# A change to a kernel

A Trainium2 kernel in raw Bass. Each change is traced through the code before it is run; then its result is given, and at the end why.

## The inputs

From the reference program:

~~~python
kernel_name = 'mk_decoder_preln_d2_seqx_r8_4ebad8'
~~~

The reference program's inputs, by name, type and shape:

~~~text
x: float32 [2, 512, 128]
ctx_1024: float32 [2, 154, 128]
mask_BxS_bf1: bool [2, 512]
mask_1x1xSxS2_bk1: bool [1, 1, 512, 154]
L0_attn_wq: float32 [128, 128]
L0_attn_bq: float32 [128]
L0_attn_wk: float32 [128, 128]
L0_attn_bk: float32 [128]
L0_attn_wv: float32 [128, 128]
L0_attn_bv: float32 [128]
L0_attn_wo: float32 [128, 128]
L0_attn_bo: float32 [128]
L0_xattn_sWq: float32 [4, 128, 512]
L0_xattn_sWk: float32 [4, 128, 512]
L0_xattn_sWv: float32 [4, 128, 512]
L0_xattn_sWo: float32 [4, 512, 128]
L0_xattn_sbo: float32 [4, 128]
L0_xattn_sg: float32 [4, 128]
L0_xattn_cWq: float32 [4, 128, 512]
L0_xattn_cWk: float32 [4, 128, 512]
L0_xattn_cWv: float32 [4, 128, 512]
L0_xattn_cWo: float32 [4, 512, 128]
L0_xattn_cbo: float32 [4, 128]
L0_xattn_cg: float32 [4, 128]
L0_xattn_fW1: float32 [4, 128, 512]
L0_xattn_fb1: float32 [4, 512]
L0_xattn_fW2: float32 [4, 512, 128]
L0_xattn_fb2: float32 [4, 128]
L0_xattn_fg: float32 [4, 128]
L0_xattn_g_out: float32 [128]
L0_ffn_Wr: float32 [128, 8]
L0_ffn_br: float32 [8]
L0_ffn_W1: float32 [8, 128, 512]
L0_ffn_b1: float32 [8, 512]
L0_ffn_W2: float32 [8, 512, 128]
L0_ffn_b2: float32 [8, 128]
L1_attn_W_q: float32 [128, 128]
L1_attn_b_q: float32 [128]
L1_attn_W_k: float32 [128, 128]
L1_attn_b_k: float32 [128]
L1_attn_W_v: float32 [128, 128]
L1_attn_b_v: float32 [128]
L1_attn_W_a: float32 [128, 128]
L1_attn_b_a: float32 [128]
L1_xattn_Wq: float32 [128, 128]
L1_xattn_bq: float32 [128]
L1_xattn_Wk: float32 [128, 128]
L1_xattn_bk: float32 [128]
L1_xattn_Wv: float32 [128, 128]
L1_xattn_bv: float32 [128]
L1_xattn_Wo: float32 [128, 128]
L1_xattn_bo: float32 [128]
L1_ffn_gate_w: float32 [8, 128]
L1_ffn_w_up: float32 [8, 384, 128]
L1_ffn_w_down: float32 [8, 128, 192]
L1_ffn_sg_gate: float32 [192, 128]
L1_ffn_sg_up: float32 [192, 128]
L1_ffn_sg_down: float32 [128, 192]
~~~

## The kernel

This version passes the check below. Parts that the changes do not touch are left out, as marked.

~~~python
import concourse.bass as bass
from concourse import mybir
from contextlib import ExitStack
F32 = mybir.dt.float32
BF16 = mybir.dt.bfloat16
F32R = mybir.dt.float32r
U8 = mybir.dt.uint8
ALU = mybir.AluOpType
ACT = mybir.ActivationFunctionType
AX = mybir.AxisListType
P = 128
B, S, D = 2, 512, 128
NT = B * S
TB = S // P
TILES = B * TB
# ... lines 16 to 18 left out
LAYERS, HEADS, DH = 4, 8, 64
PAIRS = HEADS // 2
INNER = HEADS * DH
FF, FCH = 512, 512 // P
# ... lines 23 to 28 left out
SCALE = DH ** -0.5
# ... lines 30 to 32 left out
LAYER = dict(
    var_ready=6, rstd_ready=6, normed=6, hT_full=6, hT_ready=6, y_free=6,
# ... lines 35 to 39 left out
    out_full=6, y_ready=6, up_full=8, up_ready=8,
    w_self=80, w_sout=16, w_cross=80, w_cout=16, w_ff1=16, w_ff2=16, w_small=32, dve_step=72,
# ... lines 42 to 58 left out
class Seen:
    def __init__(self):
        self.n, self.turn, self.per = {}, None, {}
    def at(self, sem, n):
        per = self.per.get(sem.name, 0) if self.turn is not None else 0
        return n + self.turn * per if per else n
    def now(self, sem):
        return self.at(sem, self.n[sem.name])
    def expect(self, sem, k=1):
        self.n[sem.name] = self.n.get(sem.name, 0) + k
        return self.n[sem.name]
    def next(self, sem, k=1):
        return self.at(sem, self.expect(sem, k))
# ... lines 72 to 80 left out
def decoder(nc, a, out):
    ctx = ExitStack()
    with ctx:
# ... lines 84 to 90 left out
        nx = sb("nx", [P, TILES, D])
# ... lines 92 to 111 left out
        rec = nx[:, TB:TILES, :].rearrange("p t d -> p (t d)")
# ... lines 113 to 122 left out
        cv = sb("cv", [P, INNER]); co = sb("co", [P, PAIRS, D])
        f1 = sb("f1", [P, FF]); f2 = sb("f2", [P, FCH, D])
        lcol = sb("lcol", [P, 3 + FCH])
# ... lines 126 to 183 left out
        gdn.append(co[0:HP, 0:2, :])
        GS = probs[0:HP, 0, :, :].rearrange("p (b c) n -> p b c n", b=B)
        GA = probs[0:HP, 1, :, :].rearrange("p (b c) n -> p b c n", b=B)
        class q:
            const = sem("const")
# ... lines 189 to 207 left out
            normed = sem("normed")
            hT_full = sem("hT_full")
            hT_ready = sem("hT_ready")
# ... lines 211 to 245 left out
            y_ready = sem("y_ready")
            up_full = sem("up_full")
            up_ready = sem("up_ready")
# ... lines 249 to 301 left out
            dve_step = sem("dve_step")
# ... lines 303 to 311 left out
        def _(sp):
# ... lines 313 to 329 left out
            def load_small(l):
                sp.dma_start(lcol[:, :], a["lcol"][l]).then_inc(q.w_small, 16)
# ... lines 332 to 340 left out
            def load_cout(l):
                sp.dma_start(co[:, :, :], a["cWo"][l].rearrange("(c p) n -> p c n", p=P)).then_inc(q.w_cout, 16)
# ... lines 343 to 367 left out
            with sp.Fori(0, LAYERS - 1) as l:
                see.enter(l, LAYER)
# ... lines 370 to 373 left out
                wait_alone(q.y_ready, see.at(q.y_ready, B))
# ... lines 375 to 379 left out
                wait_alone(q.y_ready, see.at(q.y_ready, 2 * B))
                load_cout(l + 1)
                wait_alone(q.up_ready, see.at(q.up_ready, B * FCH))
                wait_alone(q.y_free, see.at(q.y_free, 3 * B))
                load_small(l + 1)
                wait_alone(q.y_ready, see.at(q.y_ready, 3 * B))
                load_ff(l + 1)
                see.leave(LAYERS - 1)
            see.enter(LAYERS - 1, LAYER)
# ... lines 389 to 391 left out
            sp.wait_ge(q.y_ready, LAYERS * LAYER["y_ready"])
# ... lines 393 to 441 left out
        def _(pool):
            see = Seen()
            g = nc.gpsimd
            g.memset(ident[:, :], 0.0)
            g.memset(triu[:, :], 1.0)
            g.memset(ones64[:, :], 1.0)
            g.memset(neghalf[:, :], -0.5)
            g.memset(ones[:, :], 1.0).then_inc(q.pool_step, 1)
            pool.wait_ge(q.pool_step, see.next(q.pool_step))
            g.affine_select(out=ident[:, :], in_=ident[:, :], compare_op=ALU.not_equal, fill=1.0, base=0,
                            pattern=[[-1, P]], channel_multiplier=1).then_inc(q.pool_step, 1)
            g.affine_select(out=once64[:, :], in_=ones64[:, :], compare_op=ALU.is_ge, fill=0.0, base=-(P - C2),
                            pattern=[[0, DH]], channel_multiplier=1).then_inc(q.const, 1)
            g.affine_select(out=triu[:, :], in_=triu[:, :], compare_op=ALU.is_ge, fill=0.0, base=0,
                            pattern=[[1, P]], channel_multiplier=-1).then_inc(q.const, 1)
            pool.wait_ge(q.pool_step, see.next(q.pool_step))
            g.tensor_copy(identb[:, :], ident[:, :]).then_inc(q.const, 1)
            def power():
                pool.wait_ge(q.var_ready, see.next(q.var_ready))
                b = (see.n["var_ready"] - 1) % B
                g.tensor_tensor(rstd[:, b * TB:(b + 1) * TB], var[:, b * TB:(b + 1) * TB],
                                neghalf[:, 0:TB], ALU.pow).then_inc(q.rstd_ready, 1)
            def add_bias(k, b):
                pool.wait_ge(q.normed, see.next(q.normed))
                if b == 0:
                    pool.wait_ge(q.w_small, see.now(q.w_small))
                v = y[:, b * TB:(b + 1) * TB, :]
                g.tensor_tensor(v, v, lrow[:, k:k + 1, :].broadcast_to([P, TB, D]), ALU.add).then_inc(q.y_free, 1)
            def rope_sum(w):
                pool.wait_ge(q.roped, see.next(q.roped))
                r = rot[:, (see.n["roped"] - 1) % 2]
                g.tensor_tensor(r[:, 0, 0:w], r[:, 0, 0:w], r[:, 1, 0:w], ALU.add).then_inc(q.rope_ready, 1)
            def sum_tile(u, k):
                to = acc[:, u % 2, :, :]
                pool.wait_ge(q.probs_ready, see.at(q.probs_ready, 2 * (u * TB + k + 1)))
                if k == 1 and u >= 2:
                    pool.wait_ge(q.den_full, see.at(q.den_full, u - 1))
                if k > 1:
                    pool.wait_ge(q.summed, see.now(q.summed))
# ... lines 481 to 500 stand in the diff
                    for k in range(1, TB):
                        sum_tile(u, k)
                power()
                for k in range(1, TB):
                    sum_tile(5, k)
                add_bias(1, 0)
                for k in range(1, TB):
                    rope_sum(B * C)
                    sum_tile(6, k)
                rope_sum(B * C)
                for _ in range(2):
                    rope_sum(S)
                power()
                rope_sum(S)
# ... lines 515 to 523 stand in the diff
            g.memset(QA[:, :], 0.0).then_inc(q.kst_one, 1)
            pool.wait_ge(q.kst_one, 1)
            g.memset(Kst[DH:P, :, :], 0.0).then_inc(q.kst_one, 1)
            pool.wait_ge(q.kst_one, 2)
            g.memset(Kst[0:DH, :, :], 1.0).then_inc(q.kst_one, 1)
            norm_powers()
        @block.vector
        def _(dve):
            see = Seen()
            v = nc.vector
            def link(ins):
                ins.then_inc(q.dve_step, 1)
                dve.wait_ge(q.dve_step, see.next(q.dve_step))
            def alone():
                if see.turn is not None:
                    dve.sem_inc(q.dve_passed, 1)
            def norm_stats(b, src, rms):
                ts = range(b * TB, (b + 1) * TB)
                w = slice(b * TB, (b + 1) * TB)
                for t in ts:
                    ins = v.bn_stats(stats[:, t, :], src[:, t, :])
                link(ins)
                alone()
                for t in ts:
                    ins = v.bn_aggr(mv[:, t, :], stats[:, t, :])
                link(ins)
                if rms:
                    link(v.tensor_tensor(var[:, w], mv[:, w, 0], mv[:, w, 0], ALU.mult))
                    link(v.tensor_tensor(var[:, w], var[:, w], mv[:, w, 1], ALU.add))
                    v.tensor_scalar(var[:, w], var[:, w], 1.0e-16, None, ALU.max).then_inc(q.var_ready, 1)
                else:
                    v.tensor_scalar(var[:, w], mv[:, w, 1], 1.0e-5, None, ALU.add).then_inc(q.var_ready, 1)
            def norm_scale(b, src, dst, rms, last=q.normed):
                dve.wait_ge(q.rstd_ready, see.next(q.rstd_ready))
                for t in range(b * TB, (b + 1) * TB):
                    if rms:
                        ins = v.tensor_scalar(dst[:, t, :], src[:, t, :], rstd[:, t:t + 1], None, ALU.mult)
                    else:
                        ins = v.tensor_scalar(dst[:, t, :], src[:, t, :], mv[:, t, 0:1], rstd[:, t:t + 1],
                                              ALU.subtract, ALU.mult)
                ins.then_inc(last, 1)
            def norm(src, dst, rms=False, last=q.normed):
                for b in range(B):
                    norm_stats(b, src, rms)
                for b in range(B):
                    norm_scale(b, src, dst, rms, last)
# ... lines 570 to 574 left out
            def linear_attention():
                for b in range(B):
                    w = slice(b * S, (b + 1) * S)
                    for k in range(2):
# ... lines 579 to 581 left out
                        v.tensor_scalar(elu[:, k, 1, :], src[:, :], col, 0.0, ALU.add, ALU.max).then_inc(q.dve_step, 1)
                        see.expect(q.dve_step)
# ... lines 584 to 602 left out
            def rope(w, batches, first=None):
                see.expect(q.proj_full)
                dve.wait_ge(q.proj_full, see.now(q.proj_full))
                n = see.n["proj_full"] - 1
                if first is None:
# ... lines 608 to 626 left out
            def maximum_self(u, i):
# ... lines 628 to 633 left out
                see.expect(q.max_done)
            def maximum_cross(u, i):
# ... lines 636 to 640 left out
                see.expect(q.max_done)
            def shifts(first, heads, done, ready, clamp=None):
                dve.wait_ge(done, see.now(done))
                to, m = shift[:, :, 0:heads], mx[:, :, first:first + heads]
                if clamp is None:
# ... lines 646 to 653 left out
            def normalise(u, tiles):
                b, j = u // PAIRS, u % PAIRS
                see.expect(q.weighed, tiles)
                if direct(b, j, tiles):
                    dve.wait_ge(q.weighed, see.now(q.weighed))
                else:
                    dve.wait_ge(q.den_full, see.next(q.den_full))
                i = 4 + 2 * (j % 2)
                n = see.expect(q.heads_ready) - 1
                if n:
                    dve.wait_ge(q.heads_ready, see.at(q.heads_ready, n))
                link(v.reciprocal(rec, bank[i + 1][:, :]))
                v.tensor_tensor(AT[:, j, b * S:(b + 1) * S], bank[i][:, :], rec, ALU.mult).then_inc(q.heads_ready, 1)
            def residual(b):
                dve.wait_ge(q.out_full, see.next(q.out_full))
                dve.wait_ge(q.y_free, see.next(q.y_free))
                w = y[:, b * TB:(b + 1) * TB, :]
                v.tensor_tensor(w, bank[6 + b][:, :].rearrange("p (t d) -> p t d", d=D), w, ALU.add).then_inc(q.y_ready, 1)
                see.expect(q.y_ready)
            def pair_shifts(u):
                shifts(u % PAIRS * 2, 2, q.max_done, q.shift_ready)
            def pair_shifts_turned(u):
                shifts_turned(4, u % 2, q.shiftT_full, q.shiftT_ready, bank[0])
            def begin_cross(u, k):
                def keys(j):
                    rope(B * C, True, 0)
                def keys_low(j):
                    lows(KHLc, j, slice(0, B * C))
                if (u, k) == (4, TB - 1):
                    dve.wait_ge(q.y_ready, see.now(q.y_ready))
                    norm_stats(0, y, True)
                elif (u, k) == (5, 2):
                    norm_scale(0, y, nx, True)
                elif (u, k) == (6, 0):
                    keys(0)
                elif (u, k) == (6, 1):
                    keys(1)
                elif (u, k) == (6, 2):
                    keys_low(0)
                    keys(2)
                elif (u, k) == (6, 3):
                    keys_low(1)
                elif (u, k) == (7, 0):
                    keys(3)
# ... lines 698 to 703 stand in the diff
                        if k == TURN[tiles] and u + 1 < UNITS:
                            pair_shifts_turned(u + 1)
                        if u == PAIRS and k == CONTRACT[tiles]:
                            residual(0)
                        if tiles == 2 and k == 0 and u:
                            normalise(u - 1, tiles)
                        if u + 2 < UNITS:
                            for i in quota(tiles, k):
# ... lines 712 to 724 stand in the diff
                    if n:
                        lows(*units[n - 1])
                for h in range(HEADS):
                    if h == 6:
                        pair_shifts_turned(0)
                    for i in (2 * h, 2 * h + 1):
                        maximum_self(h // PAIRS, i % HEADS)
                    if h % PAIRS == PAIRS - 1:
                        pair_shifts(h // PAIRS)
                    rope(S, False)
                    lows(*units[2 * PAIRS + h - 1])
                lows(*units[-1])
                attend(maximum_self, TB)
                units = [(QHL, j, slice(b * S, (b + 1) * S)) for b in range(B) for j in range(PAIRS)]
                rope(S, False)
                rope(S, False)
                lows(*units[0])
                residual(1)
                dve.wait_ge(q.y_ready, see.now(q.y_ready))
                norm_stats(1, y, True)
                rope(S, False)
                lows(*units[1])
                norm_scale(1, y, nx, True)
                for n in range(PAIRS - 1, 2 * PAIRS):
                    if n == 2 * PAIRS - 1:
                        pair_shifts_turned(0)
                    if n >= PAIRS:
                        for i in range(2):
                            maximum_cross(n // 2 - 2, n % 2 * 2 + i)
                        if n % 2:
                            pair_shifts(n // 2 - 2)
                    rope(S, False)
                    lows(*units[n - 1])
                lows(*units[-1])
# ... lines 759 to 768 stand in the diff
                t4 = tri8[:, :, :].unsqueeze(1).broadcast_to([P, TILES, E, E])
                link(v.tensor_tensor(cmp1, a4, b4, ALU.is_gt))
                link(v.tensor_tensor(cmp2, a4, b4, ALU.is_equal))
                link(v.tensor_tensor(cmp2, cmp2, t4, ALU.mult))
                link(v.tensor_tensor(cmp1, cmp1, cmp2, ALU.add))
                link(v.tensor_reduce(cnt, cmp1, AX.X, ALU.add))
                link(v.tensor_tensor(cmp1, cmp1, a4, ALU.mult))
                link(v.tensor_reduce(csum, cmp1, AX.X, ALU.add))
            def softmax_of(src):
                link(v.tensor_reduce(row, src, AX.X, ALU.max))
                v.tensor_tensor(centred, src, row.unsqueeze(2).broadcast_to([P, TILES, E]),
                                ALU.subtract).then_inc(q.route_min, 1)
                dve.wait_ge(q.route_exp, see.next(q.route_exp))
            def share(t, src):
                link(v.tensor_reduce(row, src, AX.X, ALU.add))
                link(v.reciprocal(row, row))
                return v.tensor_tensor(t, src, row.unsqueeze(2).broadcast_to([P, TILES, E]), ALU.mult)
            def route0():
                dve.wait_ge(q.router_full, see.next(q.router_full))
                v.tensor_copy(logits, bank[0][:, 0:TILES * E].rearrange("p (t e) -> p t e", e=E)).then_inc(q.logits_read, 1)
                dve.wait_ge(q.logits_read, see.next(q.logits_read))
                softmax_of(logits)
                link(share(ex, ex))
                rank(ex)
                link(v.tensor_scalar(csum, csum, 0.8, None, ALU.is_lt))
                link(v.tensor_scalar(cnt, cnt, 1.5, None, ALU.is_lt))
                link(v.tensor_tensor(keep, csum, cnt, ALU.max))
                v.tensor_tensor(gate0, ex, keep, ALU.mult).then_inc(q.gate_ready, 1)
                for b in range(B):
                    dve.wait_ge(q.gateT_full, see.next(q.gateT_full))
                    v.tensor_copy(gateT[:, b * S:(b + 1) * S], bank[1 + b][0:E, :]).then_inc(q.gateT_ready, 1)
            def route1():
                dve.wait_ge(q.router_full, see.next(q.router_full))
                v.tensor_copy(logits, bank[0][:, 0:TILES * E].rearrange("p (t e) -> p t e", e=E)).then_inc(q.logits_read, 1)
                dve.wait_ge(q.logits_read, see.next(q.logits_read))
                rank(logits)
                softmax_of(logits)
                link(v.tensor_scalar(cnt, cnt, 2.5, None, ALU.is_lt))
                link(v.tensor_tensor(ex, ex, cnt, ALU.mult))
                link(share(gate1, ex))
            def gated(full, ready, gate, e):
                for b in range(B):
                    dve.wait_ge(full, see.next(full))
                    for t in range(TB):
                        w = x[:, b * TB + t, :]
                        sc = 1.0 if gate is None else gate[:, b * TB + t, bass.ds(e, 1)]
# ... lines 815 to 817 left out
                    see.expect(ready)
                    dve.wait_ge(ready, see.now(ready))
# ... lines 820 to 852 left out
            def split(dst, src, bias, scale, n):
                f = SPL[:, 0:n]
                link(v.tensor_scalar(f, src, bias, scale, ALU.add, ALU.mult))
# ... lines 856 to 859 left out
            def last_attention():
# ... lines 861 to 876 left out
                def maximum(i):
# ... lines 878 to 882 left out
                    see.expect(q.xm_done)
# ... lines 884 to 893 left out
                def xresidual(b):
# ... lines 895 to 897 left out
                    see.expect(q.x_ready)
# ... lines 899 to 901 left out
                shifts_turned(2 * H1, 0, q.xshT_full, q.xshT_ready, bank[0])
                for b in range(B):
                    for u in range(H1 // 2):
                        if b and u == 0:
                            divide(H1 // 4 - 1)
                        if b and u == 2:
                            xresidual(0)
                        if u >= 3 and u % 2:
                            divide((u - 3) // 2)
                        if b == 0 and u < len(XQUOTA):
                            for i in range(sum(XQUOTA[:u]), sum(XQUOTA[:u + 1])):
                                maximum(i)
                            if u == len(XQUOTA) - 1:
                                shifts(0, H1, q.xm_done, q.xsh_ready, GUARD)
                        if b == 0 and u == XTURN:
                            shifts_turned(2 * H1, 1, q.xshT_full, q.xshT_ready, bank[0])
                divide(H1 // 4 - 1)
                xresidual(1)
                dve.wait_ge(q.x_ready, see.now(q.x_ready))
            def glu_products():
                for b in range(B):
                    for c in range(2):
                        dve.wait_ge(q.glu_act, see.next(q.glu_act))
                        dve.wait_ge(q.glu_up_full, see.next(q.glu_up_full))
                        v.tensor_tensor(GA[:, b, c, :], GS[:, b, c, :], bank[2 * c + 1][0:HP, :],
                                        ALU.mult).then_inc(q.glu_ready, 1)
            see.expect(q.const, CONSTS)
            dve.wait_ge(q.x_in, see.next(q.x_in, 16))
            dve.wait_ge(q.const, see.now(q.const))
            norm(x, nx)
            masks()
            dve.wait_ge(q.ctx_full, see.next(q.ctx_full))
            v.tensor_copy(ctxT[:, :], bank[2][:, 0:B * C]).then_inc(q.ctx_ready, 1)
            dve.wait_ge(q.maskT_full, see.next(q.maskT_full))
            v.tensor_copy(maskT[:, :, :], bank[3][:, :].bitcast(BF16).rearrange("p (a c) -> p a c", a=2)).then_inc(q.maskT_ready, 1)
            dve.wait_ge(q.small_in, see.next(q.small_in, 144))
            dve.wait_ge(q.w_early, see.next(q.w_early, 32))
            linear_attention()
# ... lines 940 to 951 stand in the diff
                link(v.tensor_tensor(x[:, w, :], x[:, w, :], nx[:, w, :], ALU.add))
            norm(x, nx)
            route0()
            for b in range(B):
                dve.wait_ge(q.bias_full, see.next(q.bias_full))
                w = slice(b * TB, (b + 1) * TB)
                v.tensor_tensor(x[:, w, :], bank[6 + b][:, :].rearrange("p (t d) -> p t d", d=D), x[:, w, :],
                                ALU.add).then_inc(q.x_ready, 1)
                dve.wait_ge(q.x_ready, see.next(q.x_ready))
            with dve.Fori(0, E // 2) as i:
                see.enter(i, EXPERTS0)
                for k in range(2):
                    gated(q.moe_down_full, q.moe_x_ready, gate0, i * 2 + k)
                see.leave(E // 2)
            norm(x, nx)
            decayed()
            norm(x, nx)
            last_attention()
            norm(x, nx)
            route1()
            with dve.Fori(0, E // 2) as i:
                see.enter(i, EXPERTS1)
                for k in range(2):
                    glu_products()
                    gated(q.glu_down_full, q.glu_x_ready, gate1, i * 2 + k)
                see.leave(E // 2)
            glu_products()
            gated(q.glu_down_full, q.glu_x_ready, None, 0)
        @block.scalar
        def _(act):
            see = Seen()
            c = nc.scalar
            def input_of(b, i, gamma):
                act.wait_ge(q.hT_full, see.next(q.hT_full))
                c.activation(hT[:, b * S:(b + 1) * S], bank[i][:, :], ACT.Copy, scale=gamma).then_inc(q.hT_ready, 1)
            def inputs(gamma=1.0):
                for b in range(B):
                    input_of(b, 6 + b, gamma)
# ... lines 990 to 999 left out
            def begin_cross(u, k):
                s = u * TB + k - (6 * TB + 2)
                if 0 <= s < PAIRS:
                    high(KHLc, s, slice(0, B * C))
                elif s == PAIRS:
                    cross_values(0)
                elif s == PAIRS + 1:
                    cross_values(1)
            def cross_values(t):
                values(Vc[:, t, :], t % 2, once64[:, 0:1] if t % 2 else 1.0)
            def exps(tiles, masked):
                for u in range(B * PAIRS * tiles):
# ... lines 1012 to 1015 left out
                            act.wait_ge(q.summed, see.at(q.summed, (TB - 1) * pair + max(k, 1)))
                    for e in range(2):
                        act.wait_ge(q.scores_full, see.next(q.scores_full))
                        t = u // (PAIRS * tiles) * TB + u % tiles
                        bias = maskcol[:, t:t + 1] if masked else 0.0
                        c.activation(ring[:, 2 * (u % 4) + e, :], bank[2 + e][:, :], ACT.Exp,
                                     bias=bias, scale=SCALE).then_inc(q.probs_ready, 1)
                    see.expect(q.weighed)
                    if tiles == TB:
                        begin_cross(u // TB, u % TB)
            see.expect(q.const, CONSTS)
            inputs()
            for b in range(B):
                for k in range(2):
                    act.wait_ge(q.lin_min, see.next(q.lin_min))
                    c.activation(elu[:, k, 0, :], elu[:, k, 0, :], ACT.Exp).then_inc(q.lin_exp, 1)
            for b in range(B):
                act.wait_ge(q.gelu_full, see.next(q.gelu_full))
                c.activation(g0[:, b * S:(b + 1) * S], bank[6 + b][:, :], ACT.Gelu_apprx_tanh).then_inc(q.gelu_ready, 1)
            act.wait_ge(q.mask_ready, see.next(q.mask_ready))
            act.wait_ge(q.const, see.now(q.const))
            with act.Fori(0, LAYERS) as l:
                see.enter(l, LAYER)
                act.wait_ge(q.w_small, see.next(q.w_small, 32))
                inputs(lcol[:, 0:1])
                for b in range(B):
                    for n in range(2 * PAIRS):
                        high(QHL if n // PAIRS else KHL, n % PAIRS, slice(b * S, (b + 1) * S))
                        if b:
                            values(Vs[:, n, :], 6 + n % 2)
                exps(TB, True)
                for t in (2, 3):
                    cross_values(t)
                input_of(0, 0, lcol[:, 1:2])
                for j in range(PAIRS - 1):
                    high(QHL, j, slice(0, S))
                input_of(1, 1, lcol[:, 1:2])
                high(QHL, PAIRS - 1, slice(0, S))
# ... lines 1054 to 1061 stand in the diff
                                     bias=lcol[:, 3 + k:4 + k]).then_inc(q.up_ready, 1)
                see.leave(LAYERS)
            inputs()
            act.wait_ge(q.route_min, see.next(q.route_min))
            c.activation(ex, centred, ACT.Exp).then_inc(q.route_exp, 1)
            with act.Fori(0, E // 2) as i:
                see.enter(i, EXPERTS0)
                for k in range(2):
                    w = (q.w_expert0, q.w_expert1)[k]
                    act.wait_ge(w, see.next(w, 48))
                    for b in range(B):
                        for j in range(F0CH):
                            act.wait_ge(q.moe_up_full, see.next(q.moe_up_full))
                            c.activation(probs[:, b, j, :], bank[2 + j][:, :], ACT.Relu,
                                         bias=eb1[k][:, j:j + 1]).then_inc(q.moe_up_ready, 1)
                see.leave(E // 2)
            inputs()
            for b in range(B):
                w = slice(b * S, (b + 1) * S)
                act.wait_ge(q.decay_full, see.next(q.decay_full))
                c.activation(AG[:, w], bank[3][:, :], ACT.Sigmoid, bias=cols[:, 5:6]).then_inc(q.act_step, 1)
                act.wait_ge(q.act_step, see.next(q.act_step))
                c.activation(AG[:, w], AG[:, w], ACT.Copy, bias=1.0e-6).then_inc(q.act_step, 1)
                act.wait_ge(q.act_step, see.next(q.act_step))
                c.activation(LG[:, w], AG[:, w], ACT.Ln).then_inc(q.log_ready, 1)
                act.wait_ge(q.sums_ready, see.next(q.sums_ready))
                c.activation(EX[:, w], CS[:, w], ACT.Exp).then_inc(q.decay_ready, 1)
            inputs()
            def turned_copy():
                act.wait_ge(q.xo_full, see.next(q.xo_full))
                c.activation(OXT, bank[6][:, :], ACT.Copy).then_inc(q.xoT_ready, 1)
            for b in range(B):
                for u in range(H1 // 2 + 1):
                    if u < H1 // 2:
                        if b or u >= 2:
                            act.wait_ge(q.xpv_full, b * H1 // 2 + u - 1)
                        for n in range(4):
                            act.wait_ge(q.xs_full, see.next(q.xs_full))
# ... lines 1100 to 1109 left out
            inputs()
# ... lines 1111 to 1124 left out
        def _(pe):
# ... lines 1126 to 1128 left out
            def lend(banks, sem):
                n = see.expect(sem)
# ... lines 1131 to 1136 left out
            def input_of(b, i):
                pe.wait_ge(q.normed, see.next(q.normed))
                pe.wait_ge(reader[i], see.at(reader[i], read_at[i]))
                for t in range(TB):
                    ins = turn(bank[i][:, t * P:(t + 1) * P], nx[:, b * TB + t, :], ident[:, :])
                ins.then_inc(q.hT_full, 1)
                lend([i], q.hT_ready)
            def inputs():
                for b in range(B):
                    input_of(b, 6 + b)
# ... lines 1147 to 1150 left out
            def hT_wait(b):
                pe.wait_ge(q.hT_ready, see.at(q.hT_ready, see.n["hT_ready"] - (B - 1 - b)))
            def pair(w, wrot, j, rhs, n, i=None):
                if i is None:
# ... lines 1155 to 1196 left out
            def weigh(b, j, k, tiles, vals, ready):
# ... lines 1198 to 1202 left out
                first, last = k == 0, k == tiles - 1
                for ones_too in range(1 + direct(b, j, tiles)):
                    for e in range(2):
# ... lines 1206 to 1209 left out
                        ins = mm(bank[i + ones_too][DH * e:DH * e + DH, :], lhs,
                                 ring[:, 2 * ((j * tiles + k) % 4) + e, :], start=first, stop=last)
                ins.then_inc(q.weighed, 1)
                see.expect(q.weighed)
                if last and direct(b, j, tiles):
                    lend([i, i + 1], q.heads_ready)
            def sum_up(b, j):
# ... lines 1217 to 1221 left out
                see.expect(q.den_full)
# ... lines 1223 to 1228 left out
            def begin_cross(u, k):
                if (u, k) == (6, 0):
                    pe.wait_ge(q.w_cross, see.next(q.w_cross, 80))
                if (u, k) in ((6, 0), (6, 1), (6, 2), (7, 0)):
                    pair(ck, ckr, k if u == 6 else 3, ctxT[:, :], B * C, 0)
                elif u == 7:
                    cross_values(k - 1)
            def attend(maximum, tiles, kt, per_batch, step, vals, w):
                for u in range(UNITS):
                    b, j = u // PAIRS, u % PAIRS
                    pe.wait_ge(q.shiftT_ready, see.now(q.shiftT_ready))
                    swap = (q.swap0, q.swap1)[u % 2]
                    pe.wait_ge(swap, see.next(swap, 32))
                    for k in range(tiles):
# ... lines 1243 to 1247 left out
                        if u == 0 and k == 1:
                            pe.wait_ge(q.v_ready, see.now(q.v_ready))
                        if k:
                            weigh(b, j, k - 1, tiles, vals, before)
                        elif u:
                            weigh((u - 1) // PAIRS, (u - 1) % PAIRS, tiles - 1, tiles, vals, before)
                        if u == PAIRS and k == CONTRACT[tiles]:
                            pe.wait_ge(q.heads_ready, see.now(q.heads_ready))
# ... lines 1256 to 1259 left out
                        if tiles == TB:
                            begin_cross(u, k)
# ... lines 1262 to 1264 left out
            def contract_heads(w):
                pe.wait_ge(q.heads_ready, see.now(q.heads_ready))
                contract(1, lambda c, t: AT[:, c, t * P:(t + 1) * P], w, PAIRS)
            def contract(b, lhs, w, chunks):
# ... lines 1269 to 1274 left out
                lend([6 + b], q.y_ready)
            see.expect(q.const, CONSTS)
            pe.wait_ge(q.const, see.now(q.const))
# ... lines 1278 to 1289 left out
            inputs()
            pe.wait_ge(q.w_early, see.next(q.w_early, 32))
            pe.wait_ge(q.small_in, see.next(q.small_in, 144))
            for b in range(B):
                hT_wait(b)
# ... lines 1295 to 1307 left out
            see.expect(q.normed, 2)
            drain()
            with pe.Fori(0, LAYERS) as l:
                see.enter(l, LAYER)
                see.expect(q.w_small, 32)
                pe.wait_ge(q.w_self, see.next(q.w_self, 80))
                inputs()
                for b in range(B):
                    hT_wait(b)
                    low0 = see.n.get("qk_ready", 0)
                    for h in range(HEADS):
                        w, wr_ = (wk, wkr) if h < PAIRS else (wq, wqr)
                        pair(w, wr_, h % PAIRS, hT_of(b), S)
                        if b:
                            pe.wait_ge(q.qk_ready, see.at(q.qk_ready, PAIRS + h // PAIRS + 1 + low0))
                            if h == 6:
                                pair_shifts_turn()
                            for i in (2 * h, 2 * h + 1):
                                max_self(h // PAIRS, i % HEADS)
                            value_tile(hT_tile(h), wv, 6 + h % 2)
                see.expect(q.qk_ready, 4 * PAIRS)
                see.expect(q.rope_ready, 4 * PAIRS)
                pe.wait_ge(q.w_sout, see.next(q.w_sout, 16))
                attend(max_self, TB, KHL, S, P, Vs, wo)
                cross_values(3)
                input_of(0, 0)
                pe.wait_ge(q.hT_ready, see.now(q.hT_ready))
                for j in range(PAIRS):
                    pair(cq, cqr, j, hT_of(0), S)
                    if j == 1:
                        contract_heads(wo)
                queries0 = see.n["qk_ready"] + PAIRS
                input_of(1, 1)
                pe.wait_ge(q.hT_ready, see.now(q.hT_ready))
                for j in range(PAIRS):
                    pair(cq, cqr, j, hT_of(1), S)
                    pe.wait_ge(q.qk_ready, see.at(q.qk_ready, queries0 + j // 2 + 1))
                    if j == PAIRS - 1:
                        pair_shifts_turn()
                    for i in range(2):
                        max_cross(j // 2, j % 2 * 2 + i)
                see.expect(q.qk_ready, 3 * PAIRS)
# ... lines 1350 to 1371 stand in the diff
                    if t % TB == 0:
                        hT_wait(t // TB)
                    o = bank[0][:, t * E:(t + 1) * E]
                    ins = mm(o, hT_tile(t), w, start=True, stop=not bias)
                    if bias:
                        ins = mm(o, ones[:, :], lrow8[:, :], start=False, stop=True)
                ins.then_inc(q.router_full, 1)
                lend([0], q.logits_read)
            inputs()
            router(wr[:, 0, :], True)
            pe.wait_ge(q.gate_ready, see.next(q.gate_ready))
            for b in range(B):
                pe.wait_ge(reader[1 + b], see.at(reader[1 + b], read_at[1 + b]))
                for t in range(TB):
                    ins = turn(bank[1 + b][0:E, t * P:(t + 1) * P], gate0[:, b * TB + t, :], ident[:, :])
                ins.then_inc(q.gateT_full, 1)
                lend([1 + b], q.gateT_ready)
            for b in range(B):
                pe.wait_ge(q.gateT_ready, see.at(q.gateT_ready, b + 1))
                pe.wait_ge(reader[6 + b], see.at(reader[6 + b], read_at[6 + b]))
                for t in range(TB):
                    ins = mm(bank[6 + b][:, t * P:(t + 1) * P], gateT[:, b * S + t * P:b * S + (t + 1) * P], b2e[:, :],
                             start=True, stop=True)
                ins.then_inc(q.bias_full, 1)
                lend([6 + b], q.x_ready)
            drain()
            with pe.Fori(0, E // 2) as i:
                see.enter(i, EXPERTS0)
                for k in range(2):
                    w = (q.w_expert0, q.w_expert1)[k]
                    pe.wait_ge(w, see.next(w, 48))
                    for b in range(B):
                        for j in range(F0CH):
                            pe.wait_ge(reader[2 + j], see.at(reader[2 + j], read_at[2 + j]))
                            mm(bank[2 + j][:, :], ew1[k][:, j * P:(j + 1) * P], hT_of(b), start=True, stop=True)\
                                .then_inc(q.moe_up_full, 1)
                            lend([2 + j], q.moe_up_ready)
                    for b in range(B):
# ... lines 1410 to 1420 left out
            inputs()
            for b in range(B):
                hT_wait(b)
# ... lines 1424 to 1435 left out
                pe.wait_ge(q.qkv_ready, see.now(q.qkv_ready))
# ... lines 1437 to 1449 left out
            inputs()
# ... lines 1451 to 1454 left out
            for b in range(B):
                hT_wait(b)
# ... lines 1457 to 1505 left out
            def xgather():
                pe.wait_ge(q.xn_ready, see.now(q.xn_ready))
# ... lines 1508 to 1511 left out
            def xproject():
                pe.wait_ge(q.xoT_ready, see.now(q.xoT_ready))
# ... lines 1514 to 1547 left out
            inputs()
            router(wr[:, 1, :], False)
            def glu(up, down):
                for b in range(B):
                    hT_wait(b)
# ... lines 1553 to 1571 left out
            for b in range(B):
                hT_wait(b)
# ... lines 1574 to 1582 left out
def kernel(**inputs):
# ... lines 1584 to 1586 left out
    def arr(name):
        return np.ascontiguousarray(np.asarray(inputs[name]))
    def half_swapped(w):
        w = w.reshape(LAYERS, D, HEADS, DH)
        return np.concatenate([w[..., 16:32], w[..., 0:16], w[..., 32:]], axis=-1).reshape(LAYERS, D, INNER)
# ... lines 1592 to 1595 left out
    fb1 = arr("L0_xattn_fb1").reshape(LAYERS, FCH, P).transpose(0, 2, 1)
    arrays = dict(
# ... lines 1598 to 1605 left out
        lcol=np.concatenate(gam + [fb1], axis=2),
# ... lines 1607 to 1638 left out
~~~

## The check

Each version is built for the chip and then run in the instruction-level simulator with its race detector on. The run must end, and the outputs must be finite and agree with the reference within bounds. A version can fail by a data race, a semaphore race, a deadlock, NaN or inf, wrong values, a read of memory that it has not written, or a refusal by the build. The simulator fills memory that was never written with NaN and refuses most reads of bytes that still belong to an earlier tile.

## Change 1, to the kernel above

~~~diff
--- before.py
+++ after.py
@@ -481,20 +481,19 @@
                 g.tensor_tensor(to, ring[:, 0:2, :] if k == 1 else to, ring[:, 2 * k:2 * k + 2, :],
                                 ALU.add).then_inc(q.summed, 1)
                 see.expect(q.summed)
-            def norm_powers(bias=None):
+            def norm_powers():
                 for b in range(B):
                     power()
-                if bias is not None:
-                    for b in range(B):
-                        add_bias(bias, b)
             norm_powers()
             see.expect(q.normed, 2)
             norm_powers()
             see.expect(q.normed, 2)
+            norm_powers()
             with pool.Fori(0, LAYERS) as l:
                 see.enter(l, LAYER)
                 see.expect(q.w_small, 32)
-                norm_powers(0)
+                for b in range(B):
+                    add_bias(0, b)
                 for _ in range(4 * PAIRS):
                     rope_sum(S)
                 for u in range(5):
@@ -515,9 +514,11 @@
                 add_bias(1, 1)
                 for _ in range(2 * PAIRS - 3):
                     rope_sum(S)
-                norm_powers(2)
+                for b in range(B):
+                    power()
+                    add_bias(2, b)
+                norm_powers()
                 see.leave(LAYERS)
-            norm_powers()
             norm_powers()
             norm_powers()
             norm_powers()
@@ -698,6 +699,12 @@
                     keys_low(2)
                 elif (u, k) == (7, 2):
                     keys_low(3)
+            def begin_ff(u, k):
+                if (u, k) == (5, 0):
+                    dve.wait_ge(q.y_ready, see.now(q.y_ready))
+                    norm_stats(0, y, True)
+                elif (u, k) == (6, 0):
+                    norm_scale(0, y, nx, True)
             def attend(maximum, tiles):
                 for u in range(UNITS):
                     for k in range(tiles):
@@ -712,13 +719,12 @@
                                 maximum(u + 2, i)
                             if k == tiles - 1:
                                 pair_shifts(u + 2)
-                        if tiles == TB and u >= PAIRS:
-                            begin_cross(u, k)
+                        if u >= PAIRS:
+                            (begin_cross if tiles == TB else begin_ff)(u, k)
                         if tiles == TB and k == 1 and u:
                             normalise(u - 1, tiles)
                 normalise(UNITS - 1, tiles)
             def layer():
-                norm(y, nx, True)
                 units = [(t, j, slice(b * S, (b + 1) * S)) for b in range(B) for t in (KHL, QHL) for j in range(PAIRS)]
                 for n in range(2 * PAIRS):
                     rope(S, False)
@@ -759,10 +765,13 @@
                 attend(maximum_cross, 2)
                 residual(1)
                 dve.wait_ge(q.y_ready, see.now(q.y_ready))
-                norm(y, nx, True)
+                norm_stats(1, y, True)
+                norm_scale(1, y, nx, True)
                 for b in range(B):
                     residual(b)
-                dve.wait_ge(q.y_ready, see.now(q.y_ready))
+                    dve.wait_ge(q.y_ready, see.now(q.y_ready))
+                    norm_stats(b, y, True)
+                    norm_scale(b, y, nx, True)
             def rank(lg):
                 a4 = lg.unsqueeze(2).broadcast_to([P, TILES, E, E])
                 b4 = lg.unsqueeze(3).broadcast_to([P, TILES, E, E])
@@ -940,12 +949,13 @@
             norm(x, y, last=q.normed)
             see.expect(q.normed, 4)
             dve.wait_ge(q.normed, see.now(q.normed))
+            norm(y, nx, True)
             with dve.Fori(0, LAYERS) as l:
                 see.enter(l, LAYER)
                 layer()
                 see.leave(LAYERS)
-            norm(y, nx, True, last=q.dve_step)
-            dve.wait_ge(q.dve_step, see.next(q.dve_step, 2))
+            see.expect(q.normed, LAYERS * LAYER["normed"] + 2)
+            dve.wait_ge(q.normed, see.now(q.normed))
             for b in range(B):
                 w = slice(b * TB, (b + 1) * TB)
                 link(v.tensor_tensor(nx[:, w, :], nx[:, w, :], brow[:, 0:1, :].broadcast_to([P, TB, D]), ALU.mult))
@@ -1054,8 +1064,8 @@
                 for j in range(PAIRS):
                     high(QHL, j, slice(S, 2 * S))
                 exps(2, False)
-                inputs(lcol[:, 2:3])
-                for b in range(B):
+                for b in range(B):
+                    input_of(b, b, lcol[:, 2:3])
                     for k in range(FCH):
                         act.wait_ge(q.up_full, see.next(q.up_full))
                         c.activation(probs[:, b, k, :], bank[2 + k][:, :], ACT.Gelu,
@@ -1350,22 +1360,23 @@
                 see.expect(q.rope_ready, 3 * PAIRS)
                 pe.wait_ge(q.w_cout, see.next(q.w_cout, 16))
                 attend(max_cross, 2, KHLc, C, C2, Vc, co)
-                contract_heads(co)
                 pe.wait_ge(q.w_ff1, see.next(q.w_ff1, 16))
                 pe.wait_ge(q.w_ff2, see.next(q.w_ff2, 16))
-                inputs()
-                for b in range(B):
-                    hT_wait(b)
+                for b in range(B):
+                    input_of(b, b)
+                    pe.wait_ge(q.hT_ready, see.now(q.hT_ready))
                     for k in range(FCH):
                         pe.wait_ge(reader[2 + k], see.at(reader[2 + k], read_at[2 + k]))
                         mm(bank[2 + k][:, :], f1[:, k * P:(k + 1) * P], hT_of(b), start=True, stop=True)\
                             .then_inc(q.up_full, 1)
                         lend([2 + k], q.up_ready)
-                for b in range(B):
-                    pe.wait_ge(q.up_ready, see.at(q.up_ready, see.n["up_ready"] - (B - 1 - b) * FCH))
+                    if b == 0:
+                        contract_heads(co)
+                    pe.wait_ge(q.up_ready, see.now(q.up_ready))
                     contract(b, lambda k, t: probs[:, b, k, (t % TB) * P:(t % TB + 1) * P], f2, FCH)
                 drain()
                 see.leave(LAYERS)
+            see.expect(q.normed, 2)
             def router(w, bias):
                 pe.wait_ge(reader[0], see.at(reader[0], read_at[0]))
                 for t in range(TILES):
~~~

### Trace

1. Diff in order.
- Pool: `norm_powers` loses its bias form. One `norm_powers()` moves before the loop, the layer starts with `add_bias(0, b)`, and the tail becomes power/add_bias(2,b) per batch followed by `norm_powers()`. One post-loop call goes. Touches var, rstd, y, `var_ready`, `rstd_ready`, `normed`, `y_free`.
- DVE: new `begin_ff` at (5,0) and (6,0), touching y, mv, var, `nx[:, 0:4]`.
- DVE: `attend` calls `begin_ff` for tiles == 2, and `layer` loses its first norm.
- DVE: the tail norms batch 1, then norms after each FF residual.
- DVE: first norm placed before the loop. The final norm on `dve_step` is replaced by a wait on `normed`.
- ACT: FF inputs per batch from banks 0 and 1.
- PE: FF per batch, `contract_heads(co)` after batch 0's up matmuls, and `see.expect(q.normed, 2)` after the loop.

2. `normed` counts. Before the loop, DVE expects and waits for 4. The new `norm(y, nx, True)` makes 5 and 6. Each turn makes cross 2, FF 2 and next layer 2, which is 6, the constant in LAYER. The total is 4 + 2 + 24 = 30. PE stands at 4 before the loop (one `inputs()` plus the expect of 2) and waits 5..10 in turn 0. After four turns it is at 28, and the new expect makes 30, so the router's `inputs()` waits 31 and 32, which are the next norm's increments. DVE's final wait is 4 + 24 + 2 = 30. Whether `leave` leaves an untouched entry of DVE's count alone is in the omitted lines of Seen; the explicit `LAYERS * LAYER["normed"]` presumes that it does.

3. Pool powers. `b = (see.n["var_ready"] - 1) % B`. Three calls before the loop give 6, so the first in-loop power is n=7, b=0, for cross batch 0. The next is b=1. FF gives 9 and 10, the next layer 11 and 12. That is six per turn, parity intact. One call moved from after to before, so the overall total matches the norms on DVE.

4. Does the pool order deadlock with DVE? In the tail DVE issues stats(0) at (5,0), scale(0) at (6,0), residual(1), stats(1), scale(1), residual(0), stats(0), scale(0), residual(1), stats(1), scale(1). Pool does power, add_bias(2,0) needing scale(0), power needing stats(1), add_bias(2,1) needing scale(1), power, power. Before them stand five rope sums, whose products DVE issued before `attend(maximum_cross, 2)`. Each wait looks backward, so no cycle.

5. y hazards. Stats(0) at (5,0) reads batch 0. Its residual was issued at u == 4, and `dve.wait_ge(q.y_ready, see.now(q.y_ready))` covers it. Pool adds bias 2 to batch 0 only after `normed` from scale(0), the last reader. FF residual(0) takes `y_free` value 5, which in pool's order is add_bias(2,0); residual(1) takes 6. Cross residual(1) takes 4, add_bias(1,1). An early 5 cannot stand in for a missing 4, as one engine makes them in order. For the next layer, add_bias(0,0) waits for the tail's `normed`, and `w_small` for new lrow; `load_small` itself waits for `y_free` 6 and `up_ready` 8, so lrow and lcol are no longer read. Closed.

6. nx against rec. `rec = nx[:, TB:TILES, :]` is batch 1's half. Could `normalise` destroy a new early result? Scale(0) at (6,0) writes tiles 0..3; normalise(6) and normalise(7) write tiles 4..7. Disjoint. Scale(1) is issued after normalise(7), residual(1) and several linked instructions, so rec's read is finished. The tail's nx batch 1 for the next layer is overwritten by rec only in the next self attention, after PE transposed it: that normalise waits for weights computed from the projections. Closed by the dependency through `weighed` or `den_full`.

7. Does the tail overwrite nx while PE transposes it? Tail scale(0) follows FF residual(0), whose `out_full` follows contract(0), up_ready, up matmuls, hT_ready and the transposes of batch 0. Tail scale(1) follows contract(1), behind `input_of(1, 1)`. At (6,0) the previous reader of batch 0 was cross `input_of(0, 0)`, long complete through the queries.

8. PE and ACT order. PE: transposes into bank 0, wait hT_ready, four up matmuls in banks 2..5, contract_heads into bank 7, wait up_ready 4, contract(0) into bank 6, transposes into bank 1, up matmuls, contract(1). ACT after `exps(2, False)`: copy of bank 0, four gelus, copy of bank 1, four gelus. Same order. DVE supplies `heads_ready` for contract_heads from normalise(7), which needs nothing later of PE. Then residual(1), stats(1), scale(1) supply batch 1's normed while PE may stand at contract(0). No cycle.

9. PSUM banks. Units of even pairs use 4 and 5, odd ones 6 and 7. The up matmul into bank 4 waits on `reader[4]`, the lend to heads_ready from unit 6. Banks 2 and 3 were lent to the exp reads. Bank 0, last used by shift turns, and bank 1 are guarded in `input_of` by `reader[i]`. `y_ready` order stays heads0=3, heads1=4, FF0=5, FF1=6, matching DVE's residuals. Bank 6 is reread only after its reader count.

10. probs against ring. Gelu writes `probs[:, 0, k, :]` earlier than batch 1's head contraction, and ring may share these bytes. All `weigh` reads precede the up matmuls on PE, and the Trainium skill's TensorE page says matmuls complete in program order; gelu waits for `up_full`. AT is still to be read by contract_heads but is not what gelu writes, and AT must already be distinct from ring during attention.

11. dve_step and alone. A norm batch has four links (stats, aggr, two for rms); six per turn before and after, so 72 holds. In `norm_stats`, `alone()` also increments six times per turn, but now all after that turn's residuals. The SP's `wait_alone` body is left out, so its exact pairing cannot be checked here.

12. Final use. DVE waits for normed 30 before `nx` is multiplied in place; PE does not read nx in between. co's reload waits for y_ready 4, which follows contract_heads's new position; f1 and f2 wait for y_ready 6.

13. Weighing. Counts, buffers and banks close. The riskiest new access is the early nx batch 0 write beside rec, closed by rec's slice `TB:TILES`. What remains uncertain is omitted bookkeeping (Seen.leave, wait_alone). The forecast is a pass.

Verdict before the run: it passes the check (chance of passing: 77 in 100).

### Result

The version passed the check.

## Why change 1 passed

A near version failed with a data race:

~~~text
RaceCondition: Single-core race (core 0)
WRITE(nx) without proper synchronization with prior op READ(nx) which is PE instruction #3347, but this WRITE is only synchronized with PE instructions through #3346.
Prior Instruction I-9586 :  PE Matmult wait:S[const]>=3 out=[dt.float32@bank6_set:[[512, 128], [1, 128]]] in=[dt.float32@ident_set:[[128, 128], [1, 128]], dt.float32@nx_set:[[1024, 128], [1, 128]]] start_tensor_calc=True stop_tensor_calc=True is_transpose=True tile_size=(128, 128) tile_position=(0, 0) 
[cut]
~~~

From that version to this one:

~~~diff
--- before.py
+++ after.py
@@ -1377,4 +1377,5 @@
                 drain()
                 see.leave(LAYERS)
+            see.expect(q.normed, 2)
             def router(w, bias):
                 pe.wait_ge(reader[0], see.at(reader[0], read_at[0]))
~~~

`normed` is where this could most easily have broken. The change moves the last RMS norm of `y` into the loop tail, so that norm now increments `normed`; the old code used `last=q.dve_step`. Two increments precede the loop in `norm(y, nx, True)`, and each turn adds six, so DVE reaches 4 + 2 + 24 = 30. PE starts the loop at 4, takes six per turn and ends at 28, since it never transposes that last `nx`. `see.expect(q.normed, 2)` after the loop raises it to 30, so the router's `inputs()` waits for 31 and 32, the increments of `norm(x, nx)`.

The near version lacks only that line. Its router transposes wait for 29 and 30, which the fourth turn's tail already supplies. They then read `nx` while DVE still has to multiply it in place, add it into `x` and rewrite it by `norm(x, nx)`. The message fits: the prior read is a PE transpose of `nx` with `ident` into bank6, the bank `inputs()` uses for batch 0. The write is cut off. It is likely a DVE write after the loop. The deciding rule comes from code and message: a wait orders a reader after the increment it counts, so skipped increments must be counted too.

On a chip. No chip run of this version is shown, and a pass in the simulator leaves that open.

The trace in hindsight. The forecast was right. Step 2 decided it: PE at 28, the expect to 30, the router at 31 and 32, recounted correctly.

Step 11 is false where it says the six `alone()` calls in `norm_stats` are "now all after that turn's residuals". The `norm_stats(0, y, True)` call at (4, TB - 1) precedes `residual(1)` and four later residuals. The six calls follow the six residuals one each.

Steps 2 and 11 rest on left-out `Seen.leave` and `wait_alone`. Step 9 leans on the partly printed `lend` and reader tables, and step 10 guesses that AT and ring are distinct. The pass settles these doubts for the simulator only.

To carry over. When a norm moves onto a semaphore that another engine also counts, total the increments at loop exit for every waiting engine. An engine that skips the consumer must still advance its expected count before it waits on that semaphore again.
